# A change to a kernel

A Trainium2 kernel in raw Bass. Each change is traced through the code before it is run; then its result is given, and at the end why.

## The inputs

From the reference program:

~~~python
kernel_name = 'mk_adj_resnorm_d2_adj_r2_3b7705'
~~~

The reference program's inputs, by name, type and shape:

~~~text
x: float32 [4096, 256]
adj: int32 [4096, 4096]
L0_gnn_W_self: float32 [256, 256]
L0_gnn_b_self: float32 [256]
L0_gnn_W_nb: float32 [256, 256]
L0_gnn_b_nb: float32 [256]
L0_gnn_W_comb: float32 [512, 256]
L0_gnn_b_comb: float32 [256]
L1_gnn_WQ: float32 [256, 256]
L1_gnn_WK: float32 [256, 256]
L1_gnn_WV: float32 [256, 256]
L1_gnn_we: float32 [1, 32]
L1_gnn_be: float32 [1]
~~~

## The kernel

This version passes the check below. Parts that the changes do not touch are left out, as marked.

~~~python
from contextlib import ExitStack
import concourse.bass as bass
from concourse import mybir
ALU = mybir.AluOpType
ACT = mybir.ActivationFunctionType
F32 = mybir.dt.float32
F16 = mybir.dt.float16
I32 = mybir.dt.int32
U32 = mybir.dt.uint32
U16 = mybir.dt.uint16
BF16 = mybir.dt.bfloat16
AX_X = mybir.AxisListType.X
AX_XY = mybir.AxisListType.XY
P = 128
N = 4096
D = 256
HEADS = 8
HD = D // HEADS
TILES = N // P
KC = D // P
SCALING = HD ** -0.5
EPS = 1e-5
BIG = 1e30
CHUNKS = 8
CW = N // CHUNKS
SLOTS = 16
EB = 6
EDGES = EB * P
HALF = N // 2
SKIP = 2 * N
GT = 4
GROUPS = TILES // GT
GB = GT * EB
PT = 2
PAIRS = TILES // PT
PB = PT * EB
QW = D + HEADS
KVW = 2 * D
INFO = 2 + SLOTS
class At:
    def __init__(self, i, off, step=2):
        self.i, self.off, self.step = i, off, step
    def lin(self, a, b=0):
        c = a * self.off + b
        return c if self.i is None else self.i * (a * self.step) + c
    def back(self, n):
        return At(self.i, self.off - n, self.step)
def wait(eng, sem, value):
    if not isinstance(value, int) or value > 0:
        eng.wait_ge(sem, value)
def sparse_layer1(nc, g, dr):
    ctx = ExitStack()
    with ctx:
        def sb(name, shape, dt=F32):
            return ctx.enter_context(nc.sbuf_tensor(name, shape, dt))
        def sem(name):
            return ctx.enter_context(nc.semaphore(name))
        bank = g.bank
# ... lines 59 to 64 left out
        top = sb("p1_top", [P, GT, SLOTS])
# ... lines 66 to 71 left out
        sel = sb("p1_sel", [P, GT, EDGES], F16)
        selT = sb("p1_selT", [P, GB, P])
# ... lines 74 to 98 left out
        s_mk, s_key, s_found, s_top = sem("p1_mk_ready"), sem("p1_key_ready"), sem("p1_found_ready"), sem("p1_top_ready")
        s_deg, s_start, s_rstd, s_info, s_sel = sem("p1_deg_ready"), sem("p1_start_ready"), sem("p1_rstd"), sem("p1_info_ready"), sem("p1_sel_ready")
        s_einfo, s_ix, s_colu, s_selT = sem("p1_einfo_ready"), sem("p1_index_steps"), sem("p1_colu_ready"), sem("p1_selT_ready")
# ... lines 102 to 105 left out
        def hold(eng):
            g.hold(eng)
        iota_e = g.iota_e
        def group(a, ahead):
            if a.i is None and not 0 <= a.off + ahead < GROUPS:
                return None
            return a.back(-ahead)
        def steps(eng, step):
            for q in range(3):
                step(eng, At(None, q))
            with eng.Fori(0, (GROUPS - 4) // 2) as i:
                for half in range(2):
                    step(eng, At(i, 3 + half))
            for q in range(GROUPS - 1, GROUPS + 2):
                step(eng, At(None, q))
        with nc.Block() as block:
            def sp_group(sp, a):
                for k in range(GT):
                    wait(sp, s_mk, a.lin(GT, k + 1 - GT))
                    if a.i is not None:
                        hold(sp)
                    sp.dma_start(adjt[:, k, :], dr.adj[bass.ds(a.lin(GT * P, k * P), P), :]).then_inc(s_adj[k], 16)
            @block.sync
            def _(sp):
                sp_group(sp, At(None, 0))
                sp_group(sp, At(None, 1))
                with sp.Fori(1, GROUPS // 2) as i:
                    for half in range(2):
                        sp_group(sp, At(i, half))
            def pool_group(pool, a):
                for k in range(GT):
                    if k == 0:
                        pool.wait_ge(s_colu, a.lin(1, 1))
                    wait(pool, s_agg, a.lin(GT, k + 1 - GT))
                    if a.i is not None:
                        hold(pool)
                    for b in range(EB):
                        pool.indirect_dma_start(out=xg[:, k, b, :], out_offset=None, in_=dr.x,
                                                in_offset=bass.IndirectOffsetOnAxis(ap=colu[:, a.off % 2, k * EB + b:k * EB + b + 1], axis=0),
                                                bounds_check=N - 1, oob_is_err=False).then_inc(s_gather[k], 16)
# ... lines 146 to 161 left out
            def act_mask(act, a, k):
                act.wait_ge(s_adj[k], a.lin(16, 16))
                wait(act, s_key, a.lin(GT, k - 1))
                act.activation(mk[:, k % 2, :], adjt[:, k, :], ACT.Sign).then_inc(s_mk, 1)
            def act_means(act, a):
                for k in range(GT):
                    act.wait_ge(s_agg, a.lin(GT, (k | 1) + 1))
                    if k == 0:
                        act.wait_ge(s_colu, a.lin(1, 1))
                        wait(act, s_x1, a.lin(GT, 0))
                    act.activation(agg[:, k, :], bank[k // 2][:, (k % 2) * D:(k % 2 + 1) * D], ACT.Copy,
                                   scale=rdeg[:, a.off % 2, k:k + 1]).then_inc(s_aggsb, 1)
            def act_operands(act, a, tiles):
                for k in tiles:
                    act.wait_ge(s_T, a.lin(GT, k + 1))
                    wait(act, s_lin, a.lin(GT, k - 1))
                    act.activation(xaT[:, k % 2, :, :].rearrange("p c r -> p (c r)"), bank[2 + k % 2][:, :], ACT.Copy).then_inc(s_Tc, 1)
# ... lines 179 to 202 left out
            def act_selT(act, a):
                for j in range(GB // 8):
                    act.wait_ge(s_selps, a.lin(3, j + 1))
                    act.activation(selT[:, 8 * j:8 * j + 8, :].rearrange("p b r -> p (b r)"), bank[4 + j][:, :].bitcast(F16), ACT.Copy).then_inc(s_selT, 1)
            def act_load_x(act, a):
                act.dma_start(xt[:, a.off % 2, :, :], dr.x.rearrange("(t p) d -> p t d", p=P)[:, bass.ds(a.lin(GT), GT), :]).then_inc(s_x[a.off % 2], 16)
# ... lines 209 to 280 left out
            def pe_starts(pe, a):
                pe.wait_ge(s_deg, a.lin(1, 1))
                pe.matmul(bank[7][:, GB * INFO:GB * INFO + GT], g.below[:, :], deg_h[:, :], start=True, stop=True).then_inc(s_start, 1)
            def pe_info(pe, a):
                pe.wait_ge(s_info, a.lin(1, 1))
                pe.wait_ge(s_sel, a.lin(2, 2))
                for b in range(GB):
                    last = pe.matmul(bank[7][:, b * INFO:(b + 1) * INFO], sel[:, b // EB, (b % EB) * P:(b % EB + 1) * P],
                                     info[:, b // EB, :], start=True, stop=True)
                last.then_inc(s_einfo, 1)
            def pe_selT(pe, a):
                wait(pe, s_qkvc, a.lin(GT, -GT))
                for b in range(GB):
                    last = pe.transpose(bank[4 + b // 8][:, :].bitcast(F16)[:, (b % 8) * P:(b % 8 + 1) * P],
                                        sel[:, b // EB, (b % EB) * P:(b % EB + 1) * P], g.identh[:, :])
                    if b % 8 == 7:
                        last.then_inc(s_selps, 1)
            def pe_sums(pe, a, tiles):
                pe.wait_ge(s_selT, a.lin(3, 3))
                wait(pe, s_y, a.lin(GT, 0))
                for k in tiles:
                    pe.wait_ge(s_gather[k], a.lin(16 * EB, 16 * EB))
                    for b in range(EB):
                        last = pe.matmul(bank[k // 2][:, (k % 2) * D:(k % 2 + 1) * D], selT[:, k * EB + b, :], xg[:, k, b, :],
                                         start=(b == 0), stop=(b == EB - 1))
                    last.then_inc(s_agg, 1)
# ... lines 307 to 321 left out
            def x_count(a):
                return 16 * (a.off // 2 + 1) if a.i is None else a.i * 16 + 16 * (a.off // 2 + 1)
            def pe_linear(pe, a, k):
                pe.wait_ge(s_Tc, a.lin(GT, k + 1))
                reg = bank[k // 2][:, (k % 2) * D:(k % 2 + 1) * D]
                for c in range(2 * KC):
                    pe.matmul(reg, xaT[:, k % 2, c, :], g.w_fused[:, c, :], start=(c == 0), stop=False)
                pe.matmul(reg, g.ones[:, :], g.b_fused[:, :], start=False, stop=True).then_inc(s_lin, 1)
# ... lines 330 to 365 left out
            def _(pe):
                pe_prep(pe)
                steps(pe, pe_step)
                pe.wait_ge(s_flag, 4)
                pe.matmul(bank[7][0:1, 0:1], g.over[:, 3:4], g.ones_col[:, :], start=True, stop=True).then_inc(s_flag, 1)
            def dve_prep(dve):
                for i in range(5):
                    dve.wait_ge(s_wtr, i + 1)
                    dve.tensor_copy(g.w_t[:, i, :, :].rearrange("p c n -> p (c n)"), bank[i][:, :]).then_inc(s_wtc, 1)
                dve.wait_ge(s_fuse, 1)
                for half in range(2):
                    dve.tensor_copy(g.w_fused[:, half * KC:(half + 1) * KC, :].rearrange("p c n -> p (c n)"),
                                    bank[5 + half][:, :]).then_inc(s_fusec, 1)
                dve.tensor_copy(g.b_fused[:, :], bank[7][0:1, 0:D]).then_inc(s_fusec, 1)
                dve.tensor_copy(g.w_en[:, :, :].rearrange("p c h -> p (c h)"), bank[0][:, 0:KC * HEADS]).then_inc(s_fusec, 1)
                dve.tensor_scalar(g.be_row[:, :], g.ones[0:1, 0:HEADS], g.be_col[0:1, :], None, ALU.mult).then_inc(s_fusec, 1)
# ... lines 382 to 412 left out
            def dve_index(dve, a):
# ... lines 414 to 419 left out
                def step(j):
                    dve.wait_ge(s_ix, a.lin(n, j))
# ... lines 422 to 426 left out
                hold(dve)
                dve.tensor_reduce(deg, nz[:, :, :], AX_X, ALU.add).then_inc(s_ix, 1)
                dve_top(dve, a, GT - 1, 1)
                step(2)
                hold(dve)
                dve.tensor_copy(deg_h[:, :], deg).then_inc(s_deg, 1)
                dve.tensor_scalar(deg1[:, :], deg, 1.0, None, ALU.max).then_inc(s_ix, 1)
                dve_top(dve, a, GT - 1, 2)
                dve.wait_ge(s_top, a.lin(3 * GT, 3 * GT))
                dve.tensor_scalar(info[:, :, 2:INFO], top[:, :, :], -(1.0 + HALF), None, ALU.add).then_inc(s_info, 1)
                dve.tensor_scalar(deg_half[:, :], deg, 0.5, None, ALU.subtract).then_inc(s_ix, 1)
                step(3)
                dve.reciprocal(rdeg[:, a.off % 2, :], deg1[:, :])
# ... lines 440 to 458 left out
                dve.tensor_tensor(slotm, g.iota_s[:, :].unsqueeze(1).to_broadcast([P, GB, SLOTS]),
                                  slot_e[:, :].unsqueeze(2).to_broadcast([P, GB, SLOTS]), ALU.is_equal).then_inc(s_ix, 1)
                dve.tensor_scalar(g.shift_all[:, bass.ds(a.lin(GB), GB)], slot_e[:, :], 0.0, SLOTS - 1.0, ALU.max, ALU.min)
                step(6)
                dve.tensor_tensor(cs[:, :, :], slotm, e[:, :, 2:INFO], ALU.mult).then_inc(s_ix, 1)
                step(7)
                dve.tensor_reduce(colr[:, :], cs[:, :, :], AX_X, ALU.add).then_inc(s_ix, 1)
# ... lines 466 to 470 left out
            def dve_tail(dve, a):
# ... lines 472 to 489 left out
                dve.wait_ge(s_rstd, a.lin(1, 1))
                wait(dve, s_x1store, a.lin(16, 0))
                for k in range(GT):
                    dve.tensor_scalar(x1[:, k, :], y[:, k, :], mv[:, k, 0:1], rs[:, 2, k:k + 1], ALU.subtract, ALU.mult).then_inc(s_x1, 1)
            def dve_step(dve, a):
                here, before = group(a, 0), group(a, -2)
# ... lines 496 to 506 left out
            def dve_flag(dve):
# ... lines 508 to 520 left out
                dve.wait_ge(s_flag, 5)
                dve.tensor_scalar(g.flag[:, :], bank[7][0:1, 0:1], 1.0, None, ALU.mult).then_inc(s_flag, 1)
                dve.wait_ge(s_flag, 6)
            @block.vector
            def _(dve):
                dve.wait_ge(s_const, g.N_CONST + 2)
                steps(dve, dve_step)
                dve_flag(dve)
def sparse_layer2(nc, g, dr, m):
    bank = g.bank
    hold = g.hold
    def ring(a, j):
        return (PB // 2 * (a.off % 2) + j) % 4
    def sp_pair(sp, a, load, store):
        if load is not None:
            half = load.off % 2
            wait(sp, m.s_em, load.lin(1, -1))
            hold(sp)
            sp.dma_start(m.qt[:, half, :, :], dr.q.rearrange("(t p) d -> p t d", p=P)[:, bass.ds(load.lin(PT), PT), :]).then_inc(m.s_q[half], 16)
            wait(sp, m.s_res, load.lin(PT, -PT))
            hold(sp)
            sp.dma_start(m.x1t[:, half, :, :], dr.x1.rearrange("(t p) d -> p t d", p=P)[:, bass.ds(load.lin(PT), PT), :]).then_inc(m.s_x1[half], 16)
        if store is not None:
            sp.wait_ge(m.s_out, store.lin(PT, PT))
            hold(sp)
            sp.dma_start(dr.out.rearrange("(t p) d -> p t d", p=P)[:, bass.ds(store.lin(PT), PT), :], m.o_sb[:, :, :]).then_inc(m.s_store, 16)
    def count(a):
        c = 16 * (a.off // 2 + 1)
        return c if a.i is None else a.i * 16 + c
    def pool_gather(pool, a):
        half = a.off % 2
        pool.wait_ge(m.s_colu, a.lin(1, 1))
        wait(pool, m.s_prod, a.lin(PB // 2, -(PB // 2)))
        wait(pool, m.s_vw, a.lin(1, -1))
        hold(pool)
        for b in range(PB):
            pool.indirect_dma_start(out=m.kv[:, half, b, :], out_offset=None, in_=dr.kv,
                                    in_offset=bass.IndirectOffsetOnAxis(ap=m.colu[:, half, b:b + 1], axis=0),
                                    bounds_check=N - 1, oob_is_err=False).then_inc(m.s_gather[half], 16)
    def pool_weigh(pool, a):
        half = a.off % 2
        pool.wait_ge(m.s_w, a.lin(1, 1))
        wait(pool, m.s_o, a.lin(1, 0))
        pool.tensor_tensor(m.vw[:, :, :].rearrange("p b (h d) -> p b h d", d=HD),
                           m.kv[:, half, :, D:KVW].rearrange("p b (h d) -> p b h d", d=HD),
                           m.w[:, :, :].unsqueeze(3).to_broadcast([P, PB, HEADS, HD]), ALU.mult).then_inc(m.s_vw, 1)
    def act_sel(act, a):
        act.wait_ge(m.s_sel, a.lin(2, 2))
        wait(act, m.s_qe, a.lin(PB // 2, 0))
        act.activation(m.sel32[:, :, :], m.sel[:, a.off % 2, :, :], ACT.Copy).then_inc(m.s_sel32, 1)
    def act_selT(act, a):
        for j in range(2):
            act.wait_ge(m.s_selps, a.lin(2, j + 1))
            n = min(8, PB - 8 * j)
            act.activation(m.selT[:, a.off % 2, 8 * j:8 * j + n, :].rearrange("p b r -> p (b r)"),
                           bank[6][:, :].bitcast(F16)[:, 0:n * P], ACT.Copy).then_inc(m.s_selT, 1)
    def act_exp(act, a):
        act.wait_ge(m.s_sm, a.lin(6, 3))
        act.activation(m.att[:, :, :], m.att[:, :, :], ACT.Exp).then_inc(m.s_exp, 1)
    def act_sqrt(act, a):
        act.wait_ge(m.s_ln, a.lin(3, 3))
        act.activation(m.rs[:, 1, :], m.rs[:, 0, :], ACT.Sqrt).then_inc(m.s_sqrt, 1)
    def pe_queries(pe, a):
        half = a.off % 2
        pe.wait_ge(m.s_sel32, a.lin(1, 1))
        pe.wait_ge(m.s_q[half], count(a))
        for j in range(PB // 2):
            wait(pe, m.s_prod, a.lin(PB // 2, j - 3))
            for b in (2 * j, 2 * j + 1):
                last = pe.matmul(bank[ring(a, j)][:, (b % 2) * D:(b % 2 + 1) * D],
                                 m.sel32[:, b // EB, (b % EB) * P:(b % EB + 1) * P], m.qt[:, half, b // EB, 0:D],
                                 start=True, stop=True)
            last.then_inc(m.s_qe, 1)
    def pe_scores(pe, a):
        pe.wait_ge(m.s_rhs, a.lin(1, 1))
        pe.wait_ge(m.s_selT, a.lin(2, 2))
        for t in range(PT):
            for b in range(EB):
                last = pe.matmul(bank[4][:, t * P:(t + 1) * P], m.selT[:, a.off % 2, t * EB + b, :],
                                 m.rhs[:, t * EB + b, :], start=(b == 0), stop=(b == EB - 1))
        last.then_inc(m.s_s, 1)
    def pe_hard(pe, a):
        pe.wait_ge(m.s_hard, a.lin(1, 1))
        for b in range(PB):
            last = pe.matmul(bank[5][:, b * 2 * HEADS:(b + 1) * 2 * HEADS],
                             m.sel[:, a.off % 2, b // EB, (b % EB) * P:(b % EB + 1) * P],
                             m.hard[:, b // EB, :], start=True, stop=True)
        last.then_inc(m.s_hg, 1)
    def pe_selT(pe, a, j):
        pe.wait_ge(m.s_sel, a.lin(2, 2))
        wait(pe, m.s_selT, a.lin(2, j))
        for b in range(8 * j, min(8 * j + 8, PB)):
            last = pe.transpose(bank[6][:, :].bitcast(F16)[:, (b % 8) * P:(b % 8 + 1) * P],
                                m.sel[:, a.off % 2, b // EB, (b % EB) * P:(b % EB + 1) * P], g.identh[:, :])
        last.then_inc(m.s_selps, 1)
    def pe_sum(pe, a):
        pe.wait_ge(m.s_vw, a.lin(1, 1))
        wait(pe, m.s_res, a.lin(PT, 0))
        for t in range(PT):
            for b in range(EB):
                last = pe.matmul(bank[7][:, t * D:(t + 1) * D], m.selT[:, a.off % 2, t * EB + b, :],
                                 m.vw[:, t * EB + b, :], start=(b == 0), stop=(b == EB - 1))
        last.then_inc(m.s_o, 1)
    def dve_lists(dve, a):
        half = a.off % 2
        dve.tensor_copy(m.colu[:, half, :], g.colu_all[:, bass.ds(a.lin(PB), PB)]).then_inc(m.s_colu, 1)
        wait(dve, m.s_selT, a.lin(2, -2))
        hold(dve)
        for k in range(PT):
            last = dve.tensor_scalar(m.sel[:, half, k, :], g.iota_e[:, :], g.start_all[:, bass.ds(a.lin(PT, k), 1)],
                                     g.end_all[:, bass.ds(a.lin(PT, k), 1)], ALU.max, ALU.min)
        last.then_inc(m.s_sel, 1)
        dve.wait_ge(m.s_sel, a.lin(2, 1))
        dve.tensor_tensor(m.sel[:, half, :, :], m.sel[:, half, :, :], g.iota_e[:, :].unsqueeze(1).to_broadcast([P, PT, EDGES]),
                          ALU.is_equal).then_inc(m.s_sel, 1)
    def dve_products(dve, a):
        half = a.off % 2
        dve.wait_ge(m.s_gather[half], gathered(a))
        for j in range(PB // 2):
            dve.wait_ge(m.s_qe, a.lin(PB // 2, j + 1))
            dve.tensor_tensor(m.prod[:, 2 * j:2 * j + 2, :], bank[ring(a, j)][:, :].rearrange("p (b d) -> p b d", d=D),
                              m.kv[:, half, 2 * j:2 * j + 2, 0:D], ALU.mult).then_inc(m.s_prod, 1)
        dve.wait_ge(m.s_prod, a.lin(PB // 2, PB // 2))
        dve.tensor_reduce(m.se[:, :, :], m.prod[:, :, :].rearrange("p b (h d) -> p b h d", d=HD), AX_X, ALU.add).then_inc(m.s_se, 1)
        for k in range(PT):
            deg = g.deg_all[:, bass.ds(a.lin(PT, k), 1)]
            dve.tensor_scalar(m.past[:, 0, k, :], g.iota_s[:, :], deg, -BIG, ALU.is_ge, ALU.mult)
            dve.scalar_tensor_tensor(m.past[:, 1, k, :], g.iota_s[:, :], deg, g.two_to[:, :], ALU.is_lt, ALU.mult).then_inc(m.s_past, 1)
        dve.wait_ge(m.s_se, a.lin(1, 1))
        dve.tensor_tensor(m.rhs[:, :, :].rearrange("p b (h s) -> p b h s", h=HEADS),
                          g.slot_all[:, bass.ds(a.lin(PB), PB), :].unsqueeze(2).to_broadcast([P, PB, HEADS, SLOTS]),
                          m.se[:, :, :].unsqueeze(3).to_broadcast([P, PB, HEADS, SLOTS]), ALU.mult).then_inc(m.s_rhs, 1)
        dve.wait_ge(m.s_past, a.lin(2, 2))
        dve.tensor_tensor(m.em[:, :, :].rearrange("p t (h s) -> p t h s", h=HEADS),
                          m.past[:, 0, :, :].unsqueeze(2).to_broadcast([P, PT, HEADS, SLOTS]),
                          m.qt[:, half, :, D:QW].unsqueeze(3).to_broadcast([P, PT, HEADS, SLOTS]), ALU.add).then_inc(m.s_em, 1)
    def gathered(a):
        c = 16 * PB * (a.off // 2 + 1)
        return c if a.i is None else a.i * (16 * PB) + c
    def dve_softmax(dve, a):
        def by_head(x):
            return x.rearrange("p t (h s) -> p t h s", h=HEADS)
        def over_slots(x):
            return x.unsqueeze(3).to_broadcast([P, PT, HEADS, SLOTS])
        att = by_head(m.att[:, :, :])
        dve.wait_ge(m.s_s, a.lin(1, 1))
        dve.wait_ge(m.s_em, a.lin(1, 1))
        dve.tensor_tensor(m.att[:, :, :], bank[4][:, 0:PT * P].rearrange("p (t n) -> p t n", n=P), m.em[:, :, :], ALU.add).then_inc(m.s_sm, 1)
        dve.wait_ge(m.s_sm, a.lin(6, 1))
        dve.tensor_reduce(m.mx[:, 0, :, :], att, AX_X, ALU.max).then_inc(m.s_sm, 1)
        dve.wait_ge(m.s_sm, a.lin(6, 2))
        dve.tensor_tensor(att, att, over_slots(m.mx[:, 0, :, :]), ALU.subtract).then_inc(m.s_sm, 1)
        dve.wait_ge(m.s_exp, a.lin(1, 1))
        dve.tensor_reduce(m.mx[:, 1, :, :], att, AX_X, ALU.add).then_inc(m.s_sm, 1)
        dve.wait_ge(m.s_sm, a.lin(6, 4))
        dve.reciprocal(m.mx[:, 2, :, :], m.mx[:, 1, :, :]).then_inc(m.s_sm, 1)
        dve.wait_ge(m.s_sm, a.lin(6, 5))
        dve.tensor_tensor(att, att, over_slots(m.mx[:, 2, :, :]), ALU.mult).then_inc(m.s_sm, 1)
        dve.wait_ge(m.s_sm, a.lin(6, 6))
        dve.tensor_reduce(m.mx[:, 3, :, :], att, AX_X, ALU.max).then_inc(m.s_top, 1)
        dve.wait_ge(m.s_top, a.lin(3, 1))
        dve.tensor_tensor(by_head(m.top[:, :, :]), att, over_slots(m.mx[:, 3, :, :]), ALU.is_equal).then_inc(m.s_top, 1)
        dve.wait_ge(m.s_top, a.lin(3, 2))
        dve.tensor_tensor(by_head(m.top[:, :, :]), by_head(m.top[:, :, :]),
                          m.past[:, 1, :, :].unsqueeze(2).to_broadcast([P, PT, HEADS, SLOTS]), ALU.mult).then_inc(m.s_top, 1)
        dve.wait_ge(m.s_top, a.lin(3, 3))
        with nc.allow_low_precision("whole numbers up to 255"):
            dve.tensor_reduce(m.hard[:, :, :], m.top[:, :, :].rearrange("p t (n s) -> p t n s", s=8), AX_X, ALU.add).then_inc(m.s_hard, 1)
    def dve_weights(dve, a):
        dve.wait_ge(m.s_hg, a.lin(1, 1))
        bits = bank[5][:, 0:PB * 2 * HEADS].rearrange("p (b h n) -> p b h n", h=HEADS, n=2)
        dve.tensor_scalar(m.high[:, :, :], bits[:, :, :, 1], 256.0, None, ALU.mult).then_inc(m.s_bits, 1)
        dve.wait_ge(m.s_bits, a.lin(4, 1))
        dve.tensor_tensor(m.code[:, :, :], m.high[:, :, :], bits[:, :, :, 0], ALU.add).then_inc(m.s_bits, 1)
        dve.wait_ge(m.s_bits, a.lin(4, 2))
        dve.tensor_tensor(m.code[:, :, :], m.code[:, :, :],
                          g.shift_all[:, bass.ds(a.lin(PB), PB)].unsqueeze(2).to_broadcast([P, PB, HEADS]),
                          ALU.logical_shift_right).then_inc(m.s_bits, 1)
        dve.wait_ge(m.s_bits, a.lin(4, 3))
        dve.tensor_scalar(m.code[:, :, :], m.code[:, :, :], 1, None, ALU.bitwise_and).then_inc(m.s_bits, 1)
        wait(dve, m.s_vw, a.lin(1, 0))
        dve.wait_ge(m.s_bits, a.lin(4, 4))
        dve.tensor_copy(m.w[:, :, :], m.code[:, :, :]).then_inc(m.s_w, 1)
    def dve_norm(dve, a):
        half = a.off % 2
        dve.wait_ge(m.s_o, a.lin(1, 1))
        dve.wait_ge(m.s_x1[half], count(a))
        wait(dve, m.s_out, a.lin(PT, 0))
        for k in range(PT):
            dve.scalar_tensor_tensor(m.y[:, k, :], bank[7][:, k * D:(k + 1) * D], 1.0 / HEADS, m.x1t[:, half, k, :],
                                     ALU.mult, ALU.add).then_inc(m.s_res, 1)
        dve.wait_ge(m.s_res, a.lin(PT, PT))
        for k in range(PT):
            last = dve.bn_stats(m.stats[:, k, :], m.y[:, k, :])
        last.then_inc(m.s_ln, 1)
        dve.wait_ge(m.s_ln, a.lin(3, 1))
        hold(dve)
        for k in range(PT):
            last = dve.bn_aggr(m.mv[:, k, :], m.stats[:, k, :])
        last.then_inc(m.s_ln, 1)
        dve.wait_ge(m.s_ln, a.lin(3, 2))
        dve.tensor_scalar(m.rs[:, 0, :], m.mv[:, :, 1], EPS, None, ALU.add).then_inc(m.s_ln, 1)
    def dve_apply(dve, a):
        dve.wait_ge(m.s_sqrt, a.lin(1, 1))
        dve.reciprocal(m.rs[:, 2, :], m.rs[:, 1, :]).then_inc(m.s_rstd, 1)
        wait(dve, m.s_store, a.lin(16, 0))
        dve.wait_ge(m.s_rstd, a.lin(1, 1))
        for k in range(PT):
            dve.tensor_scalar(m.o_sb[:, k, :], m.y[:, k, :], m.mv[:, k, 0:1], m.rs[:, 2, k:k + 1], ALU.subtract, ALU.mult).then_inc(m.s_out, 1)
    def steps(eng, body):
        for q in range(2):
            body(eng, At(None, q))
        with eng.Fori(0, (PAIRS - 2) // 2) as i:
            for half in range(2):
                body(eng, At(i, 2 + half))
        for q in range(PAIRS, PAIRS + 2):
            body(eng, At(None, q))
    def there(a, back):
        if a.i is None and not 0 <= a.off - back < PAIRS:
            return None
        return a.back(back)
    def sync(sp):
        def body(sp, a):
            sp_pair(sp, a, there(a, 0), there(a, 2))
        steps(sp, body)
        sp.wait_ge(m.s_store, 16 * PAIRS)
    def gpsimd(pool):
        pool.memset(m.kv[:, :, :, :], 0.0).then_inc(m.s_kvz, 1)
        pool.wait_ge(m.s_kvz, 1)
        pool_gather(pool, At(None, 0))
        def body(pool, a):
            if (b := there(a, 1)) is not None:
                pool_weigh(pool, b)
            if (b := there(a, -1)) is not None:
                pool_gather(pool, b)
# ... lines 756 to 760 left out
        for q in range(PAIRS - 2, PAIRS + 1):
            body(pool, At(None, q))
    def scalar(act):
        act_sel(act, At(None, 0))
        act_selT(act, At(None, 0))
        def body(act, a):
            if (b := there(a, 2)) is not None:
                act_sqrt(act, b)
            if (b := there(a, -1)) is not None:
                act_sel(act, b)
                act_selT(act, b)
            if (b := there(a, 0)) is not None:
                act_exp(act, b)
        for q in range(2):
            body(act, At(None, q))
        with act.Fori(0, (PAIRS - 4) // 2) as i:
            for half in range(2):
                body(act, At(i, 2 + half))
        for q in range(PAIRS - 2, PAIRS + 2):
            body(act, At(None, q))
    def tensor(pe):
        def body(pe, a):
            if (b := there(a, 0)) is not None:
                pe_queries(pe, b)
            if (b := there(a, 1)) is not None:
                pe_sum(pe, b)
            if (b := there(a, -1)) is not None:
                pe_selT(pe, b, 0)
            if (b := there(a, 0)) is not None:
                pe_scores(pe, b)
            if (b := there(a, -1)) is not None:
                pe_selT(pe, b, 1)
            if (b := there(a, 0)) is not None:
                pe_hard(pe, b)
        pe_selT(pe, At(None, 0), 0)
        pe_selT(pe, At(None, 0), 1)
        for q in range(2):
            body(pe, At(None, q))
        with pe.Fori(0, (PAIRS - 4) // 2) as i:
            for half in range(2):
                body(pe, At(i, 2 + half))
        for q in range(PAIRS - 2, PAIRS + 1):
            body(pe, At(None, q))
    def vector(dve):
        dve_lists(dve, At(None, 0))
        def body(dve, a):
            if (b := there(a, 1)) is not None:
                dve_weights(dve, b)
            if (b := there(a, -1)) is not None:
                dve_lists(dve, b)
            if (b := there(a, 2)) is not None:
                dve_norm(dve, b)
            if (b := there(a, 0)) is not None:
                dve_products(dve, b)
            if (b := there(a, 2)) is not None:
                dve_apply(dve, b)
            if (b := there(a, 0)) is not None:
                dve_softmax(dve, b)
        for q in range(3):
            body(dve, At(None, q))
        with dve.Fori(0, (PAIRS - 4) // 2) as i:
            for half in range(2):
                body(dve, At(i, 3 + half))
        for q in range(PAIRS - 1, PAIRS + 2):
            body(dve, At(None, q))
    return dict(sync=sync, gpsimd=gpsimd, scalar=scalar, tensor=tensor, vector=vector)
def dense_layers(nc, g, dr, m):
    def agg_sync(sp):
        sp.dma_start(m.x_all[:, :, :], dr.x.rearrange("(t p) d -> p t d", p=P)).then_inc(m.s_xall, 16)
        with sp.Fori(0, TILES) as t:
            sp.dma_start(m.adjt[:, :], dr.adj[bass.ds(t * P, P), :]).then_inc(m.s_adj, 16)
            sp.wait_ge(m.s_aggs, t + 1)
            g.hold(sp)
            sp.dma_start(dr.agg[bass.ds(t * P, P), :], m.agg_sb[:, :]).then_inc(m.s_aggst, 16)
            sp.wait_ge(m.s_aggst, t * 16 + 16)
            g.hold(sp)
    def agg_vector(dve):
        with dve.Fori(0, TILES) as t:
            dve.wait_ge(m.s_adj, t * 16 + 16)
            dve.tensor_scalar(m.mask[:, :], m.adjt[:, :], 0.0, None, ALU.is_gt).then_inc(m.s_mask, 1)
            dve.wait_ge(m.s_mask, t + 1)
            dve.tensor_reduce(m.deg[:, 0:1], m.mask[:, :], AX_X, ALU.add).then_inc(m.s_deg, 1)
            dve.wait_ge(m.s_deg, t * 3 + 1)
            dve.tensor_scalar(m.deg[:, 1:2], m.deg[:, 0:1], 1.0, None, ALU.max).then_inc(m.s_deg, 1)
            dve.wait_ge(m.s_deg, t * 3 + 2)
            dve.reciprocal(m.deg[:, 2:3], m.deg[:, 1:2]).then_inc(m.s_deg, 1)
            for b in range(4):
                dve.wait_ge(m.s_mT, t * 4 + (b + 1))
# ... lines 849 to 851 left out
            dve.wait_ge(m.s_deg, t * 3 + 3)
            dve.tensor_scalar(m.agg_sb[:, :], g.bank[4][:, 0:D], m.deg[:, 2:3], None, ALU.mult).then_inc(m.s_aggs, 1)
    def agg_tensor(pe):
        pe.wait_ge(m.s_xall, 16)
# ... lines 856 to 904 left out
    def tail_vector(dve):
        with dve.Fori(0, TILES) as t:
# ... lines 907 to 919 left out
            dve.wait_ge(m.s_sq, t * 2 + 2)
            dve.tensor_scalar(m.x1[:, :], m.y[:, :], m.st[:, 6:7], m.st[:, 10:11], ALU.subtract, ALU.mult).then_inc(m.s_x1, 1)
            dve.wait_ge(m.s_x1T, t + 1)
            dve.tensor_copy(m.x1T[:, :, :].rearrange("p c r -> p (c r)"), g.bank[2][:, 0:D]).then_inc(m.s_x1Tc, 1)
# ... lines 924 to 926 left out
    def tail_scalar(act):
        with act.Fori(0, TILES) as t:
            act.wait_ge(m.s_ln, t * 4 + 4)
            act.activation(m.st[:, 9:10], m.st[:, 8:9], ACT.Sqrt).then_inc(m.s_sq, 1)
# ... lines 931 to 1005 left out
    def att_scalar(act):
        with act.Fori(0, HEADS) as h:
            with act.Fori(0, TILES) as t:
                n = h * TILES + t
                act.wait_ge(m.s_smx, n * 6 + 2)
                act.activation(m.sc[:, :], m.sc[:, :], ACT.Exp, bias=m.sm[:, 0:1], accum_out=m.sm[:, 1:2]).then_inc(m.s_exp, 1)
    def fin_sync(sp):
        with sp.Fori(0, TILES) as t:
            sp.dma_start(m.xa[:, 0, :], dr.x1[bass.ds(t * P, P), :]).then_inc(m.s_fl, 16)
            sp.dma_start(m.xa[:, 1, :], dr.att[bass.ds(t * P, P), :]).then_inc(m.s_fl, 16)
            sp.wait_ge(m.s_fy, t + 1)
            g.hold(sp)
            sp.dma_start(dr.out[bass.ds(t * P, P), :], m.x1[:, :]).then_inc(m.s_fst, 16)
            sp.wait_ge(m.s_fst, t * 16 + 16)
            g.hold(sp)
# ... lines 1021 to 1035 left out
    def fin_scalar(act):
        with act.Fori(0, TILES) as t:
            act.wait_ge(m.s_fln, t * 4 + 4)
            act.activation(m.st[:, 9:10], m.st[:, 8:9], ACT.Sqrt).then_inc(m.s_fsq, 1)
    def sync(sp):
        agg_sync(sp)
        tail_sync(sp)
        att_sync(sp)
        fin_sync(sp)
    def tensor(pe):
        agg_tensor(pe)
        tail_tensor(pe)
        att_tensor(pe)
    def vector(dve):
        agg_vector(dve)
        tail_vector(dve)
        att_vector(dve)
        fin_vector(dve)
    def scalar(act):
        tail_scalar(act)
        att_scalar(act)
        fin_scalar(act)
# ... lines 1058 to 1060 left out
def gnn_kernel(nc, x, adj, W_self, b_self, W_nb, b_nb, W_comb, b_comb, WQ, WK, WV, we, be, out):
    ctx = ExitStack()
    with ctx:
        def dram(name, shape):
            return nc.dram_tensor(name, shape, F32, kind="Internal").ap()
# ... lines 1066 to 1069 left out
        dr.agg, dr.qT, dr.kT, dr.v, dr.att = (dram("agg_d", [N, D]), dram("qT_d", [D, N]), dram("kT_d", [D, N]),
                                              dram("v_d", [N, D]), dram("att_d", [N, D]))
        def sb(stack, name, shape, dt=F32):
            return stack.enter_context(nc.sbuf_tensor(name, shape, dt))
        def sem(name):
            return ctx.enter_context(nc.semaphore(name))
# ... lines 1076 to 1078 left out
        g.identh = sb(ctx, "g_identh", [P, P], F16)
        g.two_to = sb(ctx, "g_two_to", [P, SLOTS])
# ... lines 1081 to 1084 left out
        g.iota_s = sb(ctx, "g_iota_s", [P, SLOTS])
# ... lines 1086 to 1097 left out
        g.deg_all = sb(ctx, "g_deg_all", [P, TILES])
# ... lines 1099 to 1106 left out
        g.bank = [ctx.enter_context(nc.psum_tensor(f"bank{i}", [P, 512], F32)) for i in range(8)]
        g.held = {}
        def hold(eng):
            name = str(eng.engine)
            if name not in g.held:
                g.held[name] = ctx.enter_context(nc.semaphore(f"held{len(g.held)}"))
            eng.sem_inc(g.held[name], 1)
        g.hold = hold
        g.N_CONST = 15 + SLOTS
        def constants(pool, s_const):
            pool.memset(g.ident[:, :], 0.0).then_inc(s_const, 1)
            pool.memset(g.identb[:, :], 0.0).then_inc(s_const, 1)
            pool.memset(g.identh[:, :], 0.0).then_inc(s_const, 1)
            for s in range(SLOTS):
                pool.memset(g.two_to[:, s:s + 1], float(1 << (s % 8))).then_inc(s_const, 1)
            pool.memset(g.below[:, :], 1.0).then_inc(s_const, 1)
            pool.memset(g.ones[:, :], 1.0).then_inc(s_const, 1)
            pool.memset(g.ones_col[:, :], 1.0).then_inc(s_const, 1)
            pool.memset(g.we_heads[:, :, :], 0.0).then_inc(s_const, 1)
            pool.wait_ge(s_const, 7 + SLOTS)
            for eye in (g.ident, g.identb, g.identh):
                pool.affine_select(out=eye[:, :], in_=eye[:, :], compare_op=ALU.not_equal, fill=1.0, base=0,
# ... lines 1129 to 1132 left out
            pool.iota(g.iota_e[:, :], [[1, EDGES]], base=0, channel_multiplier=0, **loose).then_inc(s_const, 1)
            pool.iota(g.iota_s[:, :], [[1, SLOTS]], base=0, channel_multiplier=0, **loose).then_inc(s_const, 1)
            pool.iota(g.iota_r1[:, :], [[1, P]], base=1, channel_multiplier=0, **loose).then_inc(s_const, 1)
            pool.iota(g.edge_no[:, :], [[0, GT], [P, EB]], base=0, channel_multiplier=1, **loose).then_inc(s_const, 1)
        g.constants = constants
        sparse_layer1(nc, g, dr)
        m = Names()
        with ExitStack() as stack:
# ... lines 1141 to 1144 left out
            m.vw = sb(stack, "p2_vw", [P, PB, D])
            m.sel = sb(stack, "p2_sel", [P, 2, PT, EDGES], F16)
            m.sel32 = sb(stack, "p2_sel32", [P, PT, EDGES])
            m.selT = sb(stack, "p2_selT", [P, 2, PB, P])
            m.prod = sb(stack, "p2_prod", [P, PB, D])
            m.se = sb(stack, "p2_se", [P, PB, HEADS])
            m.rhs = sb(stack, "p2_rhs", [P, PB, P])
            m.past = sb(stack, "p2_past", [P, 2, PT, SLOTS])
            m.em = sb(stack, "p2_em", [P, PT, P])
            m.att = sb(stack, "p2_att", [P, PT, P])
            m.mx = sb(stack, "p2_mx", [P, 4, PT, HEADS])
            m.top = sb(stack, "p2_top", [P, PT, P])
            m.hard = sb(stack, "p2_hard", [P, PT, 2 * HEADS], F16)
            m.high = sb(stack, "p2_high", [P, PB, HEADS])
# ... lines 1159 to 1166 left out
        m.s_res = sem("p2_res")
# ... lines 1168 to 1172 left out
        m.s_vw = sem("p2_vw")
        m.s_w = sem("p2_w")
        m.s_o = sem("p2_o")
        m.s_sel = sem("p2_sel")
        m.s_sel32 = sem("p2_sel32")
        m.s_selT = sem("p2_selT")
# ... lines 1179 to 1188 left out
        m.s_past = sem("p2_past")
        m.s_top = sem("p2_top")
        m.s_bits = sem("p2_bits")
        m.s_selps = sem("p2_selps")
        m.s_rstd = sem("p2_rstd")
        m.s_q, m.s_x1, m.s_gather = ([ctx.enter_context(nc.semaphore(f"p2_{n}{half}")) for half in range(2)]
# ... lines 1195 to 1243 left out
        d.s_o = sem("d_o")
# ... lines 1245 to 1262 left out
            def either(eng, part):
                over = eng.value_load(g.flag[0:1, 0:1], min_val=0, max_val=3)
                with eng.If(over > 0):
                    if slow[part] is not None:
                        slow[part](eng)
                with eng.Else():
                    fast[part](eng)
            @block.sync
            def _(sp):
                either(sp, "sync")
            @block.gpsimd
            def _(pool):
                either(pool, "gpsimd")
            @block.scalar
            def _(act):
                either(act, "scalar")
            @block.tensor
            def _(pe):
                either(pe, "tensor")
            @block.vector
            def _(dve):
                either(dve, "vector")
_INS = ['x', 'adj', 'L0_gnn_W_self', 'L0_gnn_b_self', 'L0_gnn_W_nb', 'L0_gnn_b_nb', 'L0_gnn_W_comb', 'L0_gnn_b_comb',
        'L1_gnn_WQ', 'L1_gnn_WK', 'L1_gnn_WV', 'L1_gnn_we', 'L1_gnn_be']
def kernel(**inputs):
# ... lines 1288 to 1293 left out
    for name in _INS:
        a = _np.ascontiguousarray(inputs[name])
        arrays[f"in_{name}"] = a
        args.append(nc.dram_tensor(f"in_{name}", a.shape, _mybir.dt.from_np(a.dtype), kind="ExternalInput").ap())
    args.append(nc.dram_tensor("out_0", (N, D), _mybir.dt.float32, kind="ExternalOutput").ap())
# ... lines 1299 to 1301 left out
~~~

## The check

Each version is built for the chip and then run in the instruction-level simulator with its race detector on. The run must end, and the outputs must be finite and agree with the reference within bounds. A version can fail by a data race, a semaphore race, a deadlock, NaN or inf, wrong values, a read of memory that it has not written, or a refusal by the build. The simulator fills memory that was never written with NaN and refuses most reads of bytes that still belong to an earlier tile.

## Change 1, to the kernel above

~~~diff
--- before.py
+++ after.py
@@ -531,6 +531,9 @@
     hold = g.hold
     def ring(a, j):
         return (PB // 2 * (a.off % 2) + j) % 4
+    def sums(a):
+        return bank[5 + 2 * (a.off % 2)]
+    bits_of = bank[4][:, PT * P:PT * P + PB * 2 * HEADS]
     def sp_pair(sp, a, load, store):
         if load is not None:
             half = load.off % 2
@@ -560,7 +563,7 @@
     def pool_weigh(pool, a):
         half = a.off % 2
         pool.wait_ge(m.s_w, a.lin(1, 1))
-        wait(pool, m.s_o, a.lin(1, 0))
+        wait(pool, m.s_o, a.lin(PT, 0))
         pool.tensor_tensor(m.vw[:, :, :].rearrange("p b (h d) -> p b h d", d=HD),
                            m.kv[:, half, :, D:KVW].rearrange("p b (h d) -> p b h d", d=HD),
                            m.w[:, :, :].unsqueeze(3).to_broadcast([P, PB, HEADS, HD]), ALU.mult).then_inc(m.s_vw, 1)
@@ -569,11 +572,10 @@
         wait(act, m.s_qe, a.lin(PB // 2, 0))
         act.activation(m.sel32[:, :, :], m.sel[:, a.off % 2, :, :], ACT.Copy).then_inc(m.s_sel32, 1)
     def act_selT(act, a):
-        for j in range(2):
+        for j in range(PT):
             act.wait_ge(m.s_selps, a.lin(2, j + 1))
-            n = min(8, PB - 8 * j)
-            act.activation(m.selT[:, a.off % 2, 8 * j:8 * j + n, :].rearrange("p b r -> p (b r)"),
-                           bank[6][:, :].bitcast(F16)[:, 0:n * P], ACT.Copy).then_inc(m.s_selT, 1)
+            act.activation(m.selT[:, a.off % 2, EB * j:EB * (j + 1), :].rearrange("p b r -> p (b r)"),
+                           bank[6][:, :].bitcast(F16)[:, 0:EB * P], ACT.Copy).then_inc(m.s_selT, 1)
     def act_exp(act, a):
         act.wait_ge(m.s_sm, a.lin(6, 3))
         act.activation(m.att[:, :, :], m.att[:, :, :], ACT.Exp).then_inc(m.s_exp, 1)
@@ -602,28 +604,30 @@
     def pe_hard(pe, a):
         pe.wait_ge(m.s_hard, a.lin(1, 1))
         for b in range(PB):
-            last = pe.matmul(bank[5][:, b * 2 * HEADS:(b + 1) * 2 * HEADS],
+            last = pe.matmul(bits_of[:, b * 2 * HEADS:(b + 1) * 2 * HEADS],
                              m.sel[:, a.off % 2, b // EB, (b % EB) * P:(b % EB + 1) * P],
                              m.hard[:, b // EB, :], start=True, stop=True)
         last.then_inc(m.s_hg, 1)
     def pe_selT(pe, a, j):
         pe.wait_ge(m.s_sel, a.lin(2, 2))
         wait(pe, m.s_selT, a.lin(2, j))
-        for b in range(8 * j, min(8 * j + 8, PB)):
-            last = pe.transpose(bank[6][:, :].bitcast(F16)[:, (b % 8) * P:(b % 8 + 1) * P],
-                                m.sel[:, a.off % 2, b // EB, (b % EB) * P:(b % EB + 1) * P], g.identh[:, :])
+        for b in range(EB):
+            last = pe.transpose(bank[6][:, :].bitcast(F16)[:, b * P:(b + 1) * P],
+                                m.sel[:, a.off % 2, j, b * P:(b + 1) * P], g.identh[:, :])
         last.then_inc(m.s_selps, 1)
-    def pe_sum(pe, a):
+    def pe_sum(pe, a, tiles):
         pe.wait_ge(m.s_vw, a.lin(1, 1))
-        wait(pe, m.s_res, a.lin(PT, 0))
-        for t in range(PT):
+        wait(pe, m.s_res, a.lin(PT, -PT))
+        for t in tiles:
             for b in range(EB):
-                last = pe.matmul(bank[7][:, t * D:(t + 1) * D], m.selT[:, a.off % 2, t * EB + b, :],
+                last = pe.matmul(sums(a)[:, t * D:(t + 1) * D], m.selT[:, a.off % 2, t * EB + b, :],
                                  m.vw[:, t * EB + b, :], start=(b == 0), stop=(b == EB - 1))
-        last.then_inc(m.s_o, 1)
-    def dve_lists(dve, a):
+            last.then_inc(m.s_o, 1)
+    def dve_indices(dve, a):
         half = a.off % 2
         dve.tensor_copy(m.colu[:, half, :], g.colu_all[:, bass.ds(a.lin(PB), PB)]).then_inc(m.s_colu, 1)
+    def dve_sel(dve, a):
+        half = a.off % 2
         wait(dve, m.s_selT, a.lin(2, -2))
         hold(dve)
         for k in range(PT):
@@ -642,26 +646,21 @@
                               m.kv[:, half, 2 * j:2 * j + 2, 0:D], ALU.mult).then_inc(m.s_prod, 1)
         dve.wait_ge(m.s_prod, a.lin(PB // 2, PB // 2))
         dve.tensor_reduce(m.se[:, :, :], m.prod[:, :, :].rearrange("p b (h d) -> p b h d", d=HD), AX_X, ALU.add).then_inc(m.s_se, 1)
-        for k in range(PT):
-            deg = g.deg_all[:, bass.ds(a.lin(PT, k), 1)]
-            dve.tensor_scalar(m.past[:, 0, k, :], g.iota_s[:, :], deg, -BIG, ALU.is_ge, ALU.mult)
-            dve.scalar_tensor_tensor(m.past[:, 1, k, :], g.iota_s[:, :], deg, g.two_to[:, :], ALU.is_lt, ALU.mult).then_inc(m.s_past, 1)
         dve.wait_ge(m.s_se, a.lin(1, 1))
         dve.tensor_tensor(m.rhs[:, :, :].rearrange("p b (h s) -> p b h s", h=HEADS),
                           g.slot_all[:, bass.ds(a.lin(PB), PB), :].unsqueeze(2).to_broadcast([P, PB, HEADS, SLOTS]),
                           m.se[:, :, :].unsqueeze(3).to_broadcast([P, PB, HEADS, SLOTS]), ALU.mult).then_inc(m.s_rhs, 1)
-        dve.wait_ge(m.s_past, a.lin(2, 2))
         dve.tensor_tensor(m.em[:, :, :].rearrange("p t (h s) -> p t h s", h=HEADS),
-                          m.past[:, 0, :, :].unsqueeze(2).to_broadcast([P, PT, HEADS, SLOTS]),
+                          m.past[:, bass.ds(a.lin(PT), PT), :].unsqueeze(2).to_broadcast([P, PT, HEADS, SLOTS]),
                           m.qt[:, half, :, D:QW].unsqueeze(3).to_broadcast([P, PT, HEADS, SLOTS]), ALU.add).then_inc(m.s_em, 1)
     def gathered(a):
         c = 16 * PB * (a.off // 2 + 1)
         return c if a.i is None else a.i * (16 * PB) + c
-    def dve_softmax(dve, a):
-        def by_head(x):
-            return x.rearrange("p t (h s) -> p t h s", h=HEADS)
-        def over_slots(x):
-            return x.unsqueeze(3).to_broadcast([P, PT, HEADS, SLOTS])
+    def by_head(x):
+        return x.rearrange("p t (h s) -> p t h s", h=HEADS)
+    def over_slots(x):
+        return x.unsqueeze(3).to_broadcast([P, PT, HEADS, SLOTS])
+    def dve_exponent(dve, a):
         att = by_head(m.att[:, :, :])
         dve.wait_ge(m.s_s, a.lin(1, 1))
         dve.wait_ge(m.s_em, a.lin(1, 1))
@@ -670,6 +669,8 @@
         dve.tensor_reduce(m.mx[:, 0, :, :], att, AX_X, ALU.max).then_inc(m.s_sm, 1)
         dve.wait_ge(m.s_sm, a.lin(6, 2))
         dve.tensor_tensor(att, att, over_slots(m.mx[:, 0, :, :]), ALU.subtract).then_inc(m.s_sm, 1)
+    def dve_choice(dve, a):
+        att = by_head(m.att[:, :, :])
         dve.wait_ge(m.s_exp, a.lin(1, 1))
         dve.tensor_reduce(m.mx[:, 1, :, :], att, AX_X, ALU.add).then_inc(m.s_sm, 1)
         dve.wait_ge(m.s_sm, a.lin(6, 4))
@@ -681,14 +682,14 @@
         dve.wait_ge(m.s_top, a.lin(3, 1))
         dve.tensor_tensor(by_head(m.top[:, :, :]), att, over_slots(m.mx[:, 3, :, :]), ALU.is_equal).then_inc(m.s_top, 1)
         dve.wait_ge(m.s_top, a.lin(3, 2))
-        dve.tensor_tensor(by_head(m.top[:, :, :]), by_head(m.top[:, :, :]),
-                          m.past[:, 1, :, :].unsqueeze(2).to_broadcast([P, PT, HEADS, SLOTS]), ALU.mult).then_inc(m.s_top, 1)
+        slots = m.top[:, :, :].rearrange("p t (h s) -> p (t h) s", s=SLOTS)
+        dve.tensor_tensor(slots, slots, g.two_to[:, :].unsqueeze(1).to_broadcast([P, PT * HEADS, SLOTS]), ALU.mult).then_inc(m.s_top, 1)
         dve.wait_ge(m.s_top, a.lin(3, 3))
         with nc.allow_low_precision("whole numbers up to 255"):
             dve.tensor_reduce(m.hard[:, :, :], m.top[:, :, :].rearrange("p t (n s) -> p t n s", s=8), AX_X, ALU.add).then_inc(m.s_hard, 1)
     def dve_weights(dve, a):
         dve.wait_ge(m.s_hg, a.lin(1, 1))
-        bits = bank[5][:, 0:PB * 2 * HEADS].rearrange("p (b h n) -> p b h n", h=HEADS, n=2)
+        bits = bits_of.rearrange("p (b h n) -> p b h n", h=HEADS, n=2)
         dve.tensor_scalar(m.high[:, :, :], bits[:, :, :, 1], 256.0, None, ALU.mult).then_inc(m.s_bits, 1)
         dve.wait_ge(m.s_bits, a.lin(4, 1))
         dve.tensor_tensor(m.code[:, :, :], m.high[:, :, :], bits[:, :, :, 0], ALU.add).then_inc(m.s_bits, 1)
@@ -703,11 +704,11 @@
         dve.tensor_copy(m.w[:, :, :], m.code[:, :, :]).then_inc(m.s_w, 1)
     def dve_norm(dve, a):
         half = a.off % 2
-        dve.wait_ge(m.s_o, a.lin(1, 1))
+        dve.wait_ge(m.s_o, a.lin(PT, PT))
         dve.wait_ge(m.s_x1[half], count(a))
         wait(dve, m.s_out, a.lin(PT, 0))
         for k in range(PT):
-            dve.scalar_tensor_tensor(m.y[:, k, :], bank[7][:, k * D:(k + 1) * D], 1.0 / HEADS, m.x1t[:, half, k, :],
+            dve.scalar_tensor_tensor(m.y[:, k, :], sums(a)[:, k * D:(k + 1) * D], 1.0 / HEADS, m.x1t[:, half, k, :],
                                      ALU.mult, ALU.add).then_inc(m.s_res, 1)
         dve.wait_ge(m.s_res, a.lin(PT, PT))
         for k in range(PT):
@@ -764,13 +765,13 @@
         act_sel(act, At(None, 0))
         act_selT(act, At(None, 0))
         def body(act, a):
-            if (b := there(a, 2)) is not None:
-                act_sqrt(act, b)
+            if (b := there(a, 0)) is not None:
+                act_exp(act, b)
             if (b := there(a, -1)) is not None:
                 act_sel(act, b)
                 act_selT(act, b)
-            if (b := there(a, 0)) is not None:
-                act_exp(act, b)
+            if (b := there(a, 2)) is not None:
+                act_sqrt(act, b)
         for q in range(2):
             body(act, At(None, q))
         with act.Fori(0, (PAIRS - 4) // 2) as i:
@@ -780,48 +781,62 @@
             body(act, At(None, q))
     def tensor(pe):
         def body(pe, a):
+            if (b := there(a, 1)) is not None:
+                pe_sum(pe, b, (0,))
             if (b := there(a, 0)) is not None:
-                pe_queries(pe, b)
-            if (b := there(a, 1)) is not None:
-                pe_sum(pe, b)
+                pe_scores(pe, b)
             if (b := there(a, -1)) is not None:
                 pe_selT(pe, b, 0)
-            if (b := there(a, 0)) is not None:
-                pe_scores(pe, b)
+            if (b := there(a, 1)) is not None:
+                pe_sum(pe, b, (1,))
             if (b := there(a, -1)) is not None:
                 pe_selT(pe, b, 1)
             if (b := there(a, 0)) is not None:
                 pe_hard(pe, b)
+            if (b := there(a, -1)) is not None:
+                pe_queries(pe, b)
         pe_selT(pe, At(None, 0), 0)
         pe_selT(pe, At(None, 0), 1)
-        for q in range(2):
+        pe_queries(pe, At(None, 0))
+        for q in range(3):
             body(pe, At(None, q))
-        with pe.Fori(0, (PAIRS - 4) // 2) as i:
+        with pe.Fori(0, (PAIRS - 5) // 2) as i:
             for half in range(2):
-                body(pe, At(i, 2 + half))
-        for q in range(PAIRS - 2, PAIRS + 1):
+                body(pe, At(i, 3 + half))
+        for q in range(3 + (PAIRS - 5) // 2 * 2, PAIRS + 1):
             body(pe, At(None, q))
     def vector(dve):
-        dve_lists(dve, At(None, 0))
+        dve.tensor_tensor(m.past[:, :, :], g.iota_s[:, :].unsqueeze(1).to_broadcast([P, TILES, SLOTS]),
+                          g.deg_all[:, :].unsqueeze(2).to_broadcast([P, TILES, SLOTS]), ALU.is_ge).then_inc(m.s_past, 1)
+        dve_indices(dve, At(None, 0))
+        dve_indices(dve, At(None, 1))
+        dve_sel(dve, At(None, 0))
+        dve.wait_ge(m.s_past, 1)
+        dve.tensor_scalar(m.past[:, :, :], m.past[:, :, :], -BIG, None, ALU.mult).then_inc(m.s_past, 1)
+        dve.wait_ge(m.s_past, 2)
         def body(dve, a):
-            if (b := there(a, 1)) is not None:
-                dve_weights(dve, b)
+            if (b := there(a, 0)) is not None:
+                dve_products(dve, b)
             if (b := there(a, -1)) is not None:
-                dve_lists(dve, b)
+                dve_sel(dve, b)
+            if (b := there(a, 0)) is not None:
+                dve_exponent(dve, b)
             if (b := there(a, 2)) is not None:
                 dve_norm(dve, b)
             if (b := there(a, 0)) is not None:
-                dve_products(dve, b)
+                dve_choice(dve, b)
             if (b := there(a, 2)) is not None:
                 dve_apply(dve, b)
+            if (b := there(a, -2)) is not None:
+                dve_indices(dve, b)
             if (b := there(a, 0)) is not None:
-                dve_softmax(dve, b)
+                dve_weights(dve, b)
         for q in range(3):
             body(dve, At(None, q))
-        with dve.Fori(0, (PAIRS - 4) // 2) as i:
+        with dve.Fori(0, (PAIRS - 5) // 2) as i:
             for half in range(2):
                 body(dve, At(i, 3 + half))
-        for q in range(PAIRS - 1, PAIRS + 2):
+        for q in range(3 + (PAIRS - 5) // 2 * 2, PAIRS + 2):
             body(dve, At(None, q))
     return dict(sync=sync, gpsimd=gpsimd, scalar=scalar, tensor=tensor, vector=vector)
 def dense_layers(nc, g, dr, m):
@@ -1149,7 +1164,7 @@
             m.prod = sb(stack, "p2_prod", [P, PB, D])
             m.se = sb(stack, "p2_se", [P, PB, HEADS])
             m.rhs = sb(stack, "p2_rhs", [P, PB, P])
-            m.past = sb(stack, "p2_past", [P, 2, PT, SLOTS])
+            m.past = sb(stack, "p2_past", [P, TILES, SLOTS])
             m.em = sb(stack, "p2_em", [P, PT, P])
             m.att = sb(stack, "p2_att", [P, PT, P])
             m.mx = sb(stack, "p2_mx", [P, 4, PT, HEADS])
~~~

### Trace

1. Hunks in order.
 - `sums(a)` is bank 5 or 7 by parity; `bits_of` is bank 4, columns 256 to 447.
 - `pool_weigh` waits `s_o` at 2a instead of a.
 - `act_selT`, `pe_selT`: two pieces of 6 blocks instead of 8 and 4, through bank 6.
 - `pe_hard` writes `bits_of`.
 - `pe_sum` takes `tiles`, waits `s_res` at 2a-2, increments `s_o` per tile.
 - `dve_lists` splits into `dve_indices` (`colu`) and `dve_sel` (`sel`).
 - `dve_products` loses the per-pair `past`; `em` reads a `past` slice.
 - `dve_softmax` splits into exponent and choice; `top` is multiplied by `g.two_to`.
 - `dve_weights`, `dve_norm` follow the new banks and counts.
 - ACT, PE and DVE bodies are reordered; PE and DVE loops change range; a DVE prologue computes `past`.
 - `m.past` becomes [P, 32, 16].

2. Trip counts. PAIRS is 16. PE and DVE run q = 0,1,2, then `Fori(0, 5)` with `At(i, 3 + half)`, pairs 3 to 12, then `range(13, ...)`, to 16 on PE and to 17 on DVE. In the loop `there` filters nothing; the extreme offset is `there(a, -2)`, at most 14, and q = 13 adds 15. Prologue indices 0 and 1 complete 0..15. ACT keeps 0..17. PE queries are 0 in the prologue and 1..15 after it. Parity: `At(i, 3)` is pair 2i+3 and off%2 is 1; backing by 1 gives off 2, pair 2i+2. `count` for off 4 gives 16(i+3), the loads of even pairs up to 2i+4. All agree.

3. Does bank 4 now collide? Scores use columns 0:256, bits 256:448, within 512. `pe_hard(q)` waits `s_hard`, which follows DVE's read of the scores (guarded by `s_sm` at 6q+1). `pe_scores(q+1)` waits `s_rhs` at q+2, produced in `dve_products(q+1)`; before that DVE ran `dve_weights(q)` and waited `s_bits` at 4q+1 and 4q+2, the completions of both bank reads. PE and DVE are never in bank 4 together. A `start=True` in the bits clears the bank's written bits; by the Trainium skill's PSUM page it clears bits and not data, and the score groups are already closed.

4. Banks 5 and 7. Sum(0) uses 5, sum(1) uses 7, sum(2) uses 5 and waits `s_res` at 2, both reads of pair 0. Middle: sum(7) waits 12, pairs 0..5 read. `dve_norm(a)` waits `s_o` at 2a+2, both tiles. Norm(5) may overlap sum(6), in different banks. Closed.

5. Is `selT` overwritten under `pe_sum`? Body q on PE is sum(q-1, tile 0), scores(q), selT(q+1,0), sum(q-1, tile 1), selT(q+1,1). Pairs q+1 and q-1 share a half. ACT writes blocks 0..5 after `s_selps` reaches 2(q+1)+1, posted after tile 0's matmuls; tile 1 reads 6..11, disjoint bytes. Blocks 6..11 are written only after selT(q+1,1), later than tile 1. The tensor engine page states that matmuls complete in program order. Here the new 6/6 split is what makes the interleave sound. Bank 6 is reused only after `s_selT` reaches 2a+j. 6·128 F16 values are 1536 bytes, inside the bank.

6. `sel`: `dve_sel(q+1)` overwrites pair q-1's half. Its readers: `pe_selT(q-1)` (wait `s_selT` at 2q), `act_sel(q-1)` (its sel32 feeds queries, then `s_qe`, which products waited for), `pe_hard(q-1)` (`dve_weights(q-1)` in body q-1 waited `s_hg`). All are ordered. `sel32` is rewritten after `s_qe` reaches 6a.

7. `colu`: `dve_indices(q+2)` in body q overwrites what gather(q) read. Products(q) in the same body waited `s_gather[half]` for all twelve gathers of q, each adding 16. Gather(q+1) reads the other half. Closed. `kv` reuse still waits `s_prod` and `s_vw`.

8. Can the reordered queues lock? Start: DVE posts `s_sel` 2; ACT runs act_sel(0) and selT(0,0); PE's two transposes and queries(0) proceed. Queries j=4 waits `s_prod` 1, which DVE's products(0) gives after j=0.
 Steady body q: products(q) needs queries(q), from PE body q-1. SP's load(q) waits `s_em` at q-1, after finishing its body q-1 (x1 load needing norm(q-3), store needing apply(q-3), both DVE body q-1). Scores(q) then gives `s_s`; exponent gives `s_sm`; ACT does exp(q) first. ACT's sel(q+1) needs `dve_sel(q+1)`, already issued before exponent. selT(q+1) needs sum(q-1,1), which needs `s_vw` q and `s_res` 2q-4, norm(q-3). Weigh(q-1) needs `s_w` q from DVE body q-1 and `s_o` 2q-2 from PE body q-1.

9. Sqrt has moved behind selT: `dve_apply(q-2)` waits it, after choice(q). Nothing ACT waits for before sqrt(q-2) comes from apply or later in DVE body q. Hard(q) follows choice(q); queries(q+1) then waits load(q+1), needing apply(q-2) through SP's store, and weights(q) needs only `s_hg` and `s_vw` q. Queries(q+1), j=4, waits `s_prod` 6q+7, made in DVE body q+1 once weights(q) ends, and `s_hg` is already posted. No cycle.
 End: PE body 16 does sum(15), DVE body 17 norm(15), ACT body 17 sqrt(15), then the last store reaches 256.

10. `past`: written by `is_ge`, waited at `s_past` 1, multiplied in place, waited at 2 before any `em`. Its inputs `iota_s` and `deg_all` are those the removed lines read. The removed `s_past` waits have no remaining consumer of the old counts. In bytes it grows from 256 to 2048 per partition, 1792 more; kv 48 KiB, vw, prod and selT 12 KiB each and the smaller printed buffers leave no sign of a limit nearby.

11. Do values change without the `is_ lt` mask on `top`? For degree above 0, a masked slot has exp of about -1e30, which is 0, and cannot equal the positive maximum. For degree 0 every slot ties and hard becomes 255, finite and exact in F16. Is that row ever picked up by an edge? The printed `deg_half` is deg - 0.5, though the line forming `end_all` is left out; with end at start - 0.5 the clamp never equals an integer, so sel is zero there. A degree-0 row also has no edge whose sum would matter to its own output: its selT column is zero too. The result stays the same.
 `p (t h) s` merges since the t stride 128 is 8·16; `two_to` broadcasts over 16 groups with the same s.

12. Single buffers across the new order. `vw` waits both tiles of the previous pair. `rhs` is rewritten after `s_s` of the previous pair; `em` after `s_sm`; `hard` after `s_hg`; `w` after `s_vw`; `y` after `s_out` 2a; `rs` after `s_sqrt` and `s_out`. `code` is rewritten after `s_hg(q)`, which on PE follows sum(q-1), hence `s_vw`, hence `s_w`. `prod` is rewritten after `s_se` was waited. Query banks: j reuses the bank of four chunks earlier and waits 6a+j-3.

13. Weighing: no fault was found. The riskiest new access is ACT's rewrite of `selT` while `pe_sum` is split around the transposes, closed by `pe_sum(pe, b, (0,))` standing before `pe_selT(pe, b, 0)` and `(1,)` before `pe_selT(pe, b, 1)`. The next is bank 4's sharing, closed by the `s_rhs` wait. The remaining doubt is the left-out `end_all` and pool loop lines. The forecast is a pass.

Verdict before the run: it passes the check (chance of passing: 88 in 100).

### Result

The version passed the check.

## Why change 1 passed

A near version failed with a data race:

~~~text
RaceCondition: Single-core race (core 0)
WRITE(p2_selT) without proper synchronization with prior op READ(p2_selT) which is PE instruction #1361, but this WRITE is only synchronized with PE instructions through #1360.
Prior Instruction I-4662 :  PE Matmult wait:S[p2_vw]>=1 out=[dt.float32@bank7_set+256:[[512, 128], [1, 256]]] in=[dt.float32@p2_vw_set+1536:[[3072, 128], [1, 256]], dt.float32@p2_selT_set+768:[[3072, 128], [1, 128]]] start_tensor_calc=True stop_tensor_calc=False tile_size=(128, 128) tile_position=(0, 0) 
[cut]
~~~

From that version to this one (the hunks that bear on the fault; 5 others are left out):

~~~diff
--- before.py
+++ after.py
@@ -570,9 +573,8 @@
         act.activation(m.sel32[:, :, :], m.sel[:, a.off % 2, :, :], ACT.Copy).then_inc(m.s_sel32, 1)
     def act_selT(act, a):
-        for j in range(2):
+        for j in range(PT):
             act.wait_ge(m.s_selps, a.lin(2, j + 1))
-            n = min(8, PB - 8 * j)
-            act.activation(m.selT[:, a.off % 2, 8 * j:8 * j + n, :].rearrange("p b r -> p (b r)"),
-                           bank[6][:, :].bitcast(F16)[:, 0:n * P], ACT.Copy).then_inc(m.s_selT, 1)
+            act.activation(m.selT[:, a.off % 2, EB * j:EB * (j + 1), :].rearrange("p b r -> p (b r)"),
+                           bank[6][:, :].bitcast(F16)[:, 0:EB * P], ACT.Copy).then_inc(m.s_selT, 1)
     def act_exp(act, a):
         act.wait_ge(m.s_sm, a.lin(6, 3))
@@ -610,14 +612,14 @@
         pe.wait_ge(m.s_sel, a.lin(2, 2))
         wait(pe, m.s_selT, a.lin(2, j))
-        for b in range(8 * j, min(8 * j + 8, PB)):
-            last = pe.transpose(bank[6][:, :].bitcast(F16)[:, (b % 8) * P:(b % 8 + 1) * P],
-                                m.sel[:, a.off % 2, b // EB, (b % EB) * P:(b % EB + 1) * P], g.identh[:, :])
+        for b in range(EB):
+            last = pe.transpose(bank[6][:, :].bitcast(F16)[:, b * P:(b + 1) * P],
+                                m.sel[:, a.off % 2, j, b * P:(b + 1) * P], g.identh[:, :])
         last.then_inc(m.s_selps, 1)
     def pe_sum(pe, a, tiles):
         pe.wait_ge(m.s_vw, a.lin(1, 1))
-        wait(pe, m.s_res, a.lin(PT, 0))
+        wait(pe, m.s_res, a.lin(PT, -PT))
         for t in tiles:
             for b in range(EB):
-                last = pe.matmul(bank[7][:, t * D:(t + 1) * D], m.selT[:, a.off % 2, t * EB + b, :],
+                last = pe.matmul(sums(a)[:, t * D:(t + 1) * D], m.selT[:, a.off % 2, t * EB + b, :],
                                  m.vw[:, t * EB + b, :], start=(b == 0), stop=(b == EB - 1))
             last.then_inc(m.s_o, 1)
~~~

The change splits `pe_sum` by tile and puts `pe_selT(pe, b, 0)` of the pair two later, which uses the same half of `selT`, between the tiles. ACT then overwrites part of that half while PE may still run tile 1, since its first copy waits only for `s_selps`, posted before tile 1's matmuls.

What keeps it right is the copy's span, `EB * j:EB * (j + 1)`. Piece 0 writes blocks 0 to 5, which only tile 0 reads, and tile 0 stands earlier on PE. Tile 1 reads blocks 6 to 11. They are written after the second `s_selps`, posted behind tile 1. The Trainium skill's tensor engine page says matmuls complete in program order.

The near version kept `8 * j:8 * j + n`, so piece 0 covered blocks 0 to 7. The message's read is at `p2_selT_set+768`, block 6 of half 0, with `p2_vw_set+1536` and `bank7_set+256`: tile 1, b = 0, and `p2_vw>=1` makes it pair 0. The write is likely pair 2's first copy, known only to follow PE #1360, while the read is #1361. The deciding rule is from the code: a wait covers only PE work issued up to the incrementing instruction.

In the original kernel the whole `pe_sum` stood before `pe_selT(pe, b, 0)`, so the 8/4 split was safe there.

On a chip. No chip run of this version is shown, and a pass in the simulator leaves that open.

The trace in hindsight. The forecast was right. Step 5 decided it, naming the 6/6 split as what makes the interleave sound; the near run confirms that.

Step 11 rested on the left-out line forming `end_all`: its claim that a degree-0 row has an all-zero `sel` was inferred from `deg_half`. The pass settles that the values agree on the tested inputs; whether those contain a degree-0 row is not shown. Step 10's space judgement was not a full sum; the build accepted it. The doubt about the left-out pool loop lines is settled for the simulator by the run ending cleanly.

To carry over. When a matmul group is split and another producer's work is placed between the parts, compare the blocks each refill piece writes with the blocks the later part still reads; the refill's wait must be posted after the last matmul that reads them.
